# A change to a kernel

A Trainium2 kernel in raw Bass. Each change is traced through the code before it is run; then its result is given, and at the end why.

## The inputs

From the reference program:

~~~python
kernel_name = 'mk_xattn_ffn_d2_seqx_r4_0f9454'
~~~

The reference program's inputs, by name, type and shape:

~~~text
x: float32 [1, 2048, 256]
ctx_1024: float32 [1, 1601, 256]
L0_xattn_Wq: float32 [256, 128]
L0_xattn_Wk: float32 [256, 128]
L0_xattn_Wv: float32 [256, 128]
L0_xattn_Wo: float32 [128, 256]
L0_xattn_bo: float32 [256]
L0_xattn_Wfc: float32 [256, 256]
L0_xattn_ln_gamma: float32 [256]
L0_xattn_ln_beta: float32 [256]
L0_ffn_router_w: float32 [8, 256]
L0_ffn_expert_bias: float32 [8]
L0_ffn_w1: float32 [8, 512, 256]
L0_ffn_w3: float32 [8, 512, 256]
L0_ffn_w2: float32 [8, 256, 512]
L0_ffn_sw1: float32 [2, 512, 256]
L0_ffn_sw3: float32 [2, 512, 256]
L0_ffn_sw2: float32 [2, 256, 512]
L1_xattn_Wq_c: float32 [256, 256]
L1_xattn_bq_c: float32 [256]
L1_xattn_Wk_s: float32 [256, 256]
L1_xattn_bk_s: float32 [256]
L1_xattn_Wv_s: float32 [256, 256]
L1_xattn_bv_s: float32 [256]
L1_xattn_Wq_s: float32 [256, 256]
L1_xattn_bq_s: float32 [256]
L1_xattn_Wk_c: float32 [256, 256]
L1_xattn_bk_c: float32 [256]
L1_xattn_Wv_c: float32 [256, 256]
L1_xattn_bv_c: float32 [256]
L1_xattn_Wg: float32 [256, 512]
L1_xattn_bg: float32 [256]
L1_ffn_gate_W: float32 [8, 256]
L1_ffn_expert_W: float32 [8, 256, 256]
L1_ffn_out_W: float32 [256, 256]
~~~

## The kernel

This version passes the check below. Parts that the changes do not touch are left out, as marked.

~~~python
import concourse.bass as bass
from concourse import mybir
from contextlib import ExitStack
F32 = mybir.dt.float32
F32R = mybir.dt.float32r
I32 = mybir.dt.int32
ALU = mybir.AluOpType
ACT = mybir.ActivationFunctionType
AX = mybir.AxisListType.X
ds = bass.ds
P = 128
D = 256
DC = D // P
S = 2048
NT = S // P
C = 1601
NC = -(-C // P)
CP = NC * P
HA = 128
E = 8
NSH = 2
F = 512
EPS = 1e-5
# ... lines 24 to 29 stand in the diff
        with eng.Fori(0, main // 2) as j:
            body(j * 2, 0, True)
            body(j * 2 + 1, 1, True)
    for i in range(main, n):
        body(i, i % 2, i + 2 < n)
def fours(eng, n, body):
    with eng.Fori(0, n // 4 - 1) as j:
# ... lines 37 to 40 left out
def pairs3(eng, n, body):
    main = (n - 3) // 2 * 2
    with eng.Fori(0, main // 2) as j:
# ... lines 44 to 47 left out
def turns(eng, n, body):
# ... lines 49 to 54 left out
def build(nc, A, out):
    top = ExitStack()
    with top:
        def sb(ctx, name, shape, dt=F32):
            return ctx.enter_context(nc.sbuf_tensor(name, shape, dt))
# ... lines 60 to 62 left out
        wide = top.enter_context(nc.psum_tensor("wide", [P, 4 * 512], F32))
# ... lines 64 to 76 left out
        XT_hi, XT_lo = split_pair(top, "XT", [P, DC, S])
        free_sems = [nc.alloc_semaphore(f"signal{i}") for i in range(140)]
        stored_results = nc.alloc_semaphore("stored_results")
# ... lines 80 to 88 left out
        def start_loads(sp):
            for dst, dram, sem in waiting_loads:
                sp.dma_start(dst, dram.rearrange("(c p) n -> p c n", p=P)).then_inc(sem, 16)
# ... lines 92 to 99 left out
        def row_statistics(dve, src, st):
            def partial(g):
                for i in range(4 * g, 4 * g + 4):
                    dve.bn_stats(out=stats[:, 6 * i:6 * i + 6], in_=src[:, D * i:D * i + D]).then_inc(st, 1)
# ... lines 104 to 120 left out
        def request_shared(ctx, tag, e, raw):
            loaded = sems(ctx, f"{tag}ld1 {tag}ld3 {tag}ld2")
            for k, w in enumerate(("w1T", "w3T", "w2T")):
# ... lines 124 to 130 stand in the diff
                sil = sb(ctx, tag + "sil", [P, 2, 512])
                gate = sb(ctx, tag + "gate", [P, 2, 512])
                g_hi, g_lo = split_pair(ctx, tag + "g", [P, FC, 512])
                xn = sb(ctx, "xn2", [P, TB * D])
                rest = sb(ctx, "rest", [P, (NT - NC) * D])
                (hd, sd, gd, ghi, glo, yd, yf) = sems(ctx, " ".join(tag + s for s in "hd sd gd ghi glo yd yf".split()))
                gathered = sems(ctx, "gathered0 gathered1 gathered2 gathered3")
                (routed_added, stat, inv, normal, turned, t_high, t_low, next_high, next_low) = sems(
                    ctx, "routed_added s1stat s1inv s1normal s1turned s1t_high s1t_low next_high next_low")
                results = [wide[:, 512 * (t // 2) + D * (t % 2):512 * (t // 2) + D * (t % 2) + D] for t in range(TB)]
# ... lines 141 to 149 left out
                    return slice(i * D, (i + 1) * D)
                def back(k, i):
# ... lines 152 to 171 stand in the diff
                        mean, var = MV[:, 2 * b * TB:2 * (b + 1) * TB:2], MV[:, 2 * b * TB + 1:2 * (b + 1) * TB:2]
                        pool.wait_ge(stat, 2 * TB * (b + 1))
                        pool.tensor_scalar(r, var, EPS, None, ALU.add).then_inc(inv, 1)
                        pool.wait_ge(inv, 4 * b + 1)
                        pool.tensor_tensor(r, r, mhalf[:, 0:TB], ALU.pow).then_inc(inv, 1)
                        pool.wait_ge(inv, 4 * b + 2)
# ... lines 178 to 188 stand in the diff
                    def silu(b, c):
                        act.wait_ge(hd, b * FC + c + 1)
# ... lines 191 to 194 left out
                    def normalise(b):
# ... lines 196 to 198 left out
                        for t in range(TB):
                            i = b * TB + t
                            act.activation(xn[:, tile(t)], X[:, tile(i)], ACT.Identity, bias=SHIFT[:, i:i + 1],
                                           scale=RSTD[:, i:i + 1]).then_inc(normal, 1)
                    def next_weight(k):
                        act.wait_ge(raw_loaded[k], 16)
                        act.activation(Wt_hi[:, k, :], raw[:, k * DC * D:(k + 1) * DC * D], ACT.Copy).then_inc(next_high, 1)
                    def token_high(b, h):
                        x = slice((b * TB + 2 * h) * P, (b * TB + 2 * h + 2) * P)
                        act.wait_ge(turned, 2 * b + h + 1)
                        act.activation(XT_hi[:, :, x], turning[h].rearrange("p (c n) -> p c n", c=DC),
                                       ACT.Copy).then_inc(t_high, 1)
                    for b in range(NB):
                        for c in range(FC):
# ... lines 213 to 215 left out
                            elif b:
# ... lines 217 to 223 left out
                    hi(NB - 1, FC - 1)
                    for h in range(2):
                        token_high(NB - 2, h)
                @blk.vector
                def _(dve):
# ... lines 229 to 235 left out
                    def lo(b, c):
                        dve.wait_ge(ghi, b * FC + c + 1)
# ... lines 238 to 244 stand in the diff
                                if k:
                                    dve.wait_ge(routed_added, 8 * b + 4 * h + t + 1)
                                dve.scalar_tensor_tensor(out=X[:, tile(i)], in0=back(k, i), scalar=w12[:, k, i:i + 1],
                                                         in1=X[:, tile(i)], op0=ALU.mult, op1=ALU.add).then_inc(routed_added, 1)
                    def add_result(b):
                        dve.wait_ge(yd, b + 1)
                        dve.wait_ge(routed_added, 8 * b + 8)
                        for t in range(TB):
                            x = X[:, tile(b * TB + t)]
                            dve.tensor_tensor(x, x, results[t], ALU.add).then_inc(yf, 1)
                    def partial(b, h):
                        for t in (2 * h, 2 * h + 1):
                            i = b * TB + t
                            dve.wait_ge(yf, i + 1)
                            dve.bn_stats(out=stats[:, 6 * i:6 * i + 6], in_=X[:, tile(i)]).then_inc(stat, 1)
                    def aggregate(b):
                        dve.wait_ge(stat, 2 * TB * b + TB)
                        for i in range(b * TB, (b + 1) * TB):
                            dve.bn_aggr(out=MV[:, 2 * i:2 * i + 2], in_=stats[:, 6 * i:6 * i + 6]).then_inc(stat, 1)
                    def next_weight(k):
                        dve.wait_ge(next_high, k + 1)
                        dve.tensor_tensor(Wt_lo[:, k, :], raw[:, k * DC * D:(k + 1) * DC * D], Wt_hi[:, k, :].bitcast(F32),
                                          ALU.subtract).then_inc(next_low, 1)
                    def token_low(b, h):
                        x = slice((b * TB + 2 * h) * P, (b * TB + 2 * h + 2) * P)
                        dve.wait_ge(t_high, 2 * b + h + 1)
                        dve.tensor_tensor(XT_lo[:, :, x], turning[h].rearrange("p (c n) -> p c n", c=DC),
                                          XT_hi[:, :, x].bitcast(F32), ALU.subtract).then_inc(t_low, 1)
                    for b in range(NB):
                        for c in range(FC):
                            gated(b, c)
                            if c:
                                lo(b, c - 1)
                            elif b:
                                lo(b - 1, FC - 1)
                            if b >= 2 and c < 2:
                                token_low(b - 2, c)
                            if b and c == 1:
                                add_result(b - 1)
                                partial(b - 1, 0)
                            if b and c == 2:
                                partial(b - 1, 1)
                                aggregate(b - 1)
                            if b and c == 0:
                                next_weight(b - 1)
                            if c >= 2:
                                add_routed(b, c - 2)
                    lo(NB - 1, FC - 1)
                    for h in range(2):
                        token_low(NB - 2, h)
                    add_result(NB - 1)
                @blk.tensor
                def _(pe):
                    def hidden(b, c):
# ... lines 299 to 302 left out
                        for which in range(2):
                            for k in range(DC):
                                m = mm3(pe, banks[2 * (c % 2) + which][:, :], up(w_hi, which, k, c),
                                        up(w_lo, which, k, c), XT_hi[:, k, x], XT_lo[:, k, x], k == 0, k == DC - 1)
                        m.then_inc(hd, 1)
                    def result(b, c):
                        if c == 0 and b:
                            pe.wait_ge(yf, TB * b)
                        pe.wait_ge(glo, b * FC + c + 1)
                        for t in range(TB):
                            m = mm3(pe, results[t], g_hi[:, c, t * P:(t + 1) * P], g_lo[:, c, t * P:(t + 1) * P],
                                    down(w_hi, c), down(w_lo, c), c == 0 and t % 2 == 0, c == FC - 1 and t % 2 == 1)
                        if c == FC - 1:
                            m.then_inc(yd, 1)
                    def turn(b, h):
                        pe.wait_ge(normal, b * TB + 2 * h + 2)
# ... lines 319 to 325 left out
                    for b in range(NB):
                        for c in range(FC):
# ... lines 328 to 333 left out
                            elif b:
                                result(b - 1, FC - 2 + c)
                    result(NB - 1, FC - 2)
# ... lines 337 to 351 stand in the diff
            def down(t, par, m):
                o = 2 * DC * F + m * D
# ... lines 354 to 356 left out
            def two(t):
                return t.rearrange("p (c n) -> p c n", c=DC)
# ... lines 359 to 365 stand in the diff
                loaded, split_done, rows_in_done = (l0, l1, l2), (w0, w1, w2), (xl0, xl1)
                def load(sp, j, first):
                    e = sp.value_load(table[0:1, 0:1] if first else table[0:1, ds(j, 1)], min_val=0, max_val=E + 1)
                    for k, w in enumerate(("w1T", "w3T", "w2T")):
                        if not first:
                            sp.wait_ge(split_done[k], j)
                        sp.dma_start(raw[:, piece(k)].rearrange("p (c n) -> p c n", n=F if k < 2 else D),
                                     A[w][ds(e, 1), :, :].rearrange("a (c p) n -> p (a c) n", p=P)).then_inc(loaded[k], 16)
                def gather(pool, j):
                    if j >= 2:
                        pool.wait_ge(td, j + 1)
                    for t in range(RB):
                        pool.indirect_dma_start(xr[:, j % 2, t, :], None, rows_in[:, :],
                                                bass.IndirectOffsetOnAxis(ap=lists[:, RB * j + t:RB * j + t + 1], axis=0))\
                            .then_inc(rows_in_done[j % 2], 16)
                def split_high(act, j, par, k):
                    act.wait_ge(loaded[k], 16 * (j + 1))
                    act.activation(w_hi[:, par, piece(k)], raw[:, piece(k)], ACT.Copy).then_inc(whi, 1)
                def split_low(dve, j, par, k):
                    dve.wait_ge(whi, j * 3 + k + 1)
                    dve.tensor_tensor(w_lo[:, par, piece(k)], raw[:, piece(k)], w_hi[:, par, piece(k)].bitcast(F32),
# ... lines 387 to 393 left out
                def row_transposes(pe, j, par, half, bank):
                    pe.wait_ge(rows_in_done[par], 16 * RB * (half + 1))
                    for c in range(DC):
                        for t in range(RB):
                            o = c * RT + t * P
                            m = pe.transpose(bank[:, o:o + P], xr[:, par, t, c * P:(c + 1) * P], ident[:, :])
                    m.then_inc(td, 1)
                with ExitStack() as ctx:
# ... lines 402 to 408 stand in the diff
                    def constant(n):
# ... lines 410 to 416 stand in the diff
                    scan_a, scan_b = (sb(ctx, n, [P, 8 + NT, E]) for n in ("scan_a", "scan_b"))
# ... lines 418 to 424 stand in the diff
                    ones = sb(ctx, "ones", [P, P], F32R)
                    below = sb(ctx, "below", [P, P], F32R)
                    hot_r = [t[:, 0, 0:NT * P].rearrange("p (i n) -> p i n", n=P) for t in (w_hi, w_lo)]
                    hot_c = [t[:, 0, NT * P:NT * (P + NL)].rearrange("p (i n) -> p i n", n=NL) for t in (w_hi, w_lo)]
                    (s_whi, s_wlo, hd, sd, gd, ghi, glo, yd, yf) = sems(
                        ctx, " ".join("s0" + s for s in "whi wlo hd sd gd ghi glo yd yf".split()))
                    (made, known, whole, ch, counted, ranked, far, near, weighed, placed, tabled, hot0, hot1, listing) = sems(
                        ctx, "made known whole ch counted ranked far near weighed placed tabled hot0 hot1 listing")
                    hots = (hot0, hot1)
                    results = [wide[:, 512 * (t // 2) + D * (t % 2):512 * (t // 2) + D * (t % 2) + D] for t in range(TB)]
                    counts, spare = wide[:, 1024:1536], wide[:, 1536:2048]
                    within, totals = (counts[:, o:o + NT * E].rearrange("p (i e) -> p i e", e=E) for o in (0, NT * E))
                    blk = ctx.enter_context(nc.Block())
                    def on_e(t, n=NT):
                        return t.unsqueeze(2).to_broadcast([P, n, E])
# ... lines 440 to 446 stand in the diff
                        for b in range(NB):
                            sp.dma_start(rows_in[b * 512:(b + 1) * 512, :].rearrange("(i p) d -> p i d", p=P),
                                         Fx[:, b * TB * D:(b + 1) * TB * D].rearrange("p (i d) -> p i d", d=D))\
                              .then_inc(rows_stored, 16)
                        sp.wait_ge(tabled, 1)
                        sp.wait_ge(s_wlo, 3)
                        load(sp, 0, True)
                    @blk.gpsimd
                    def _(pool):
                        pool.iota(rank_i.rearrange("p (i e) -> p i e", e=E), pattern=[[0, NT], [-1, E]], base=E,
                                  channel_multiplier=0).then_inc(made, 1)
                        pool.iota(lim_i.rearrange("p (i e) -> p i e", e=E), pattern=[[0, E], [RT, E]], base=0,
                                  channel_multiplier=0).then_inc(made, 1)
                        pool.iota(tl_i.rearrange("p (i e) -> p i e", e=E), pattern=[[1, NR], [0, E]], base=0,
# ... lines 461 to 467 stand in the diff
                        pool.memset(scan_b[:, 0:8, :], 0.0).then_inc(known, 1)
                        pool.memset(tiles_a[:, 0:9], 0.0).then_inc(known, 1)
                        pool.memset(tiles_b[:, 0:8], 0.0).then_inc(known, 1)
                        pool.memset(te[:, NR:NR + 1], float(E + 1)).then_inc(known, 1)
                        pool.wait_ge(whole, 1)
                        pool.affine_select(out=below[:, :], in_=ones[:, :].bitcast(F32), compare_op=ALU.is_gt, fill=0.0,
                                           base=0, pattern=[[1, P]], channel_multiplier=-1).then_inc(known, 1)
# ... lines 475 to 477 left out
                        pool.wait_ge(rows_stored, 16 * NB)
                        pool.wait_ge(listed, 1)
                        gather(pool, 0)
                        gather(pool, 1)
                    @blk.scalar
                    def _(act):
                        for k in range(3):
                            act.wait_ge(loads[k], 16)
                            act.activation(w_hi[:, 1, piece(k)], raw[:, piece(k)], ACT.Copy).then_inc(s_whi, 1)
# ... lines 487 to 510 left out
                    def _(dve):
# ... lines 512 to 534 left out
                        def link(ins):
                            links[0] += 1
                            ins.then_inc(ch, 1)
                            dve.wait_ge(ch, links[0])
# ... lines 539 to 553 left out
                        def tiles_ahead():
                            dve.wait_ge(ranked, 1)
                            link(dve.tensor_copy(scan_a[:, 9:8 + NT, :], totals[:, 0:NT - 1, :]))
                            link(dve.tensor_tensor(scan_b[:, 8:, :], scan_a[:, 8:, :], scan_a[:, 7:7 + NT, :], ALU.add))
                            link(dve.tensor_tensor(scan_a[:, 8:, :], scan_b[:, 8:, :], scan_b[:, 6:6 + NT, :], ALU.add))
                            link(dve.tensor_tensor(scan_b[:, 8:, :], scan_a[:, 8:, :], scan_a[:, 4:4 + NT, :], ALU.add))
                            link(dve.tensor_tensor(scan_a[:, 8:, :], scan_b[:, 8:, :], scan_b[:, 0:NT, :], ALU.add))
                        def experts_ahead():
                            link(dve.tensor_tensor(count_e[:, :], scan_a[:, 7 + NT, :], totals[:, NT - 1, :], ALU.add))
                            link(dve.tensor_tensor(cmp8[:, :, :], on_e(count_e[:, :], E), lim, ALU.is_gt))
                            link(dve.reduce_sum(tiles_a[:, 9:9 + E], cmp8[:, :, :], AX))
                            link(dve.tensor_tensor(tiles_b[:, 8:], tiles_a[:, 8:], tiles_a[:, 7:8 + E], ALU.add))
                            link(dve.tensor_tensor(tiles_a[:, 8:], tiles_b[:, 8:], tiles_b[:, 6:7 + E], ALU.add))
                            link(dve.tensor_tensor(tiles_b[:, 8:], tiles_a[:, 8:], tiles_a[:, 4:5 + E], ALU.add))
                        def places():
                            first, end = tiles_b[:, 8:8 + E], tiles_b[:, 9:9 + E]
                            link(dve.tensor_tensor(scan_b[:, 8:, :], scan_a[:, 8:, :], within, ALU.add))
                            link(dve.scalar_tensor_tensor(out=slot[:, :, :], in0=first.unsqueeze(1).to_broadcast([P, NT, E]),
                                                          scalar=float(RT), in1=scan_b[:, 8:, :], op0=ALU.mult, op1=ALU.add))
# ... lines 573 to 581 stand in the diff
                            end = tiles_b[:, 9:9 + E]
                            link(dve.tensor_tensor(tl, end.unsqueeze(1).to_broadcast([P, NR, E]), tl, ALU.is_le))
                            link(dve.reduce_sum(te[:, 0:NR], tl, AX))
                            link(dve.tensor_scalar(te[:, 0:NR], te[:, 0:NR], float(E - 1), None, ALU.min))
                            dve.tensor_copy(table[:, :], te[:, :]).then_inc(tabled, 1)
                        def mixing_weights():
                            dve.wait_ge(near, 1)
                            link(dve.tensor_scalar(tm[:, :], ex[:, :], 1.0, None, ALU.add))
                            link(dve.reciprocal(w12[:, 0, :], tm[:, :]))
                            dve.tensor_tensor(w12[:, 1, :], ex[:, :], w12[:, 0, :], ALU.mult).then_inc(weighed, 1)
                        def first_choices(i0):
                            if i0 == 0:
                                dve.wait_ge(placed, 1)
                            for i in range(i0, i0 + 4):
# ... lines 596 to 602 stand in the diff
                                if c:
                                    lo(b, c - 1)
                                elif b:
# ... lines 606 to 632 left out
                    def _(pe):
                        pe.sem_inc(td, 2)
# ... lines 635 to 682 left out
                        result(NB - 1, FC - 1)
                with ExitStack() as ctx:
                    sil = sb(ctx, "rsil", [P, 2, RT])
                    gate = sb(ctx, "rgate", [P, 2, RT])
                    g_hi, g_lo = split_pair(ctx, "rg", [P, FC, RT])
                    ys = sb(ctx, "rys", [P, 2, RB * D])
                    (hd, sd, gd, ghi, glo, yd, ye, ysf) = sems(ctx, "r_hd r_sd r_gd r_ghi r_glo r_yd r_ye r_ysf")
                    tbank = banks[2]
                    blk = ctx.enter_context(nc.Block())
                    def over_tiles(eng, body):
                        body(0, 0, 0, True)
                        with eng.Fori(0, NP) as k:
# ... lines 695 to 697 left out
                    def _(sp):
                        with sp.Fori(0, NP) as k:
                            load(sp, k * 2 + 1, False)
                            load(sp, k * 2 + 2, False)
                        load(sp, NR, False)
                    @blk.gpsimd
                    def _(pool):
# ... lines 705 to 717 stand in the diff
                        def silu(j, c):
                            act.wait_ge(hd, j * FC + c + 1)
                            act.activation(sil[:, c % 2, :], banks[c % 2][:, 0:RT], ACT.Silu).then_inc(sd, 1)
# ... lines 721 to 740 left out
                    def _(dve):
                        def gated(j, c):
                            dve.wait_ge(glo, j * FC + c + 1)
                            dve.wait_ge(sd, j * FC + c + 1)
                            dve.tensor_tensor(gate[:, c % 2, :], sil[:, c % 2, :], banks[c % 2][:, RT:2 * RT],
                                              ALU.mult).then_inc(gd, 1)
                        def lo(j, c):
# ... lines 748 to 757 stand in the diff
                            split_low(dve, j + 1, 1 - par, 0)
# ... lines 759 to 765 stand in the diff
                            rows_low(dve, j + 1, 1 - par, tbank[:, :])
                            gated(j, 3)
                            lo(j, 2)
# ... lines 769 to 775 stand in the diff
                        pe.sem_inc(gd, 2)
                        pe.sem_inc(ye, 1)
                        def hidden(j, par, c):
                            pe.wait_ge(gd, j * FC + c + 1)
                            for which in range(2):
                                for k in range(DC):
                                    m = mm3(pe, banks[c % 2][:, which * RT:(which + 1) * RT], up(w_hi, par, which, k, c),
                                            up(w_lo, par, which, k, c), x_hi[:, par, k, :], x_lo[:, par, k, :],
                                            k == 0, k == DC - 1)
                            m.then_inc(hd, 1)
                        def result(j, par, c):
# ... lines 787 to 790 left out
                            for t in range(RB):
                                m = mm3(pe, wide[:, 512 * t:512 * t + D], g_hi[:, c, t * P:(t + 1) * P],
                                        g_lo[:, c, t * P:(t + 1) * P], down(w_hi, par, c), down(w_lo, par, c),
# ... lines 794 to 809 left out
                            hidden(j, par, 3)
                            result(j, par, 1)
# ... lines 812 to 818 stand in the diff
                t_in = sb(ctx, tag + "tin", [P, 4 * D]) if keep is not None else xn
                st, ve, rs, ns, xe, xo, td, hd, ld, kd = sems(
# ... lines 821 to 834 left out
                def _(dve):
# ... lines 836 to 845 left out
                    def low(i, q, more):
                        dve.wait_ge(hd, i + 1)
                        dve.tensor_tensor(XT_lo[:, :, ds(i * P, P)],
                                          banks[q][:, 0:D].rearrange("p (c n) -> p c n", c=DC),
                                          XT_hi[:, :, ds(i * P, P)].bitcast(F32), ALU.subtract).then_inc(ld, 1)
# ... lines 851 to 856 left out
                def _(pe):
                    pe.sem_inc(ld, 4)
# ... lines 859 to 921 left out
        def first_attention(Q_hi, Q_lo, scale, K_hi, K_lo, V_hi, V_lo, wof, router, Fx, XT_hi, XT_lo, LG, on_sync):
            nq, nk, nk_cols = NT, NC, C
            G = -(-nk // 4)
# ... lines 925 to 927 left out
            with ExitStack() as ctx:
# ... lines 929 to 1076 left out
                def _(pool):
                    def on_four(t):
                        return t.unsqueeze(1).to_broadcast([P, 4, D])
                    def inverse(j, mv, r, h, stat, inv):
                        pool.wait_ge(stat, 2 * j + 2)
                        pool.tensor_scalar(r[:, j:j + 1], mv[:, 2 * j + 1:2 * j + 2], EPS, None, ALU.add).then_inc(inv, 1)
                        pool.wait_ge(inv, 3 * j + 1)
                        pool.tensor_tensor(r[:, j:j + 1], r[:, j:j + 1], mhalf[:, 0:1], ALU.pow).then_inc(inv, 1)
                        pool.wait_ge(inv, 3 * j + 2)
                        pool.tensor_scalar(h[:, j:j + 1], mv[:, 2 * j:2 * j + 1], r[:, j:j + 1], -1.0, ALU.mult,
                                           ALU.mult).then_inc(inv, 1)
# ... lines 1088 to 1115 left out
                def _(dve):
# ... lines 1117 to 1147 left out
                    def partial(j, src, after, stat):
                        dve.wait_ge(after, j + 1)
                        dve.bn_stats(out=stats[:, 6 * j:6 * j + 6], in_=tokens(src, j)).then_inc(stat, 1)
# ... lines 1151 to 1153 left out
                    def token_low(j):
                        x = slice(j * P, (j + 1) * P)
                        dve.wait_ge(high_done, j + 1)
                        dve.tensor_tensor(XT_lo[:, :, x], jb[:, D:2 * D].rearrange("p (c n) -> p c n", c=DC),
                                          XT_hi[:, :, x].bitcast(F32), ALU.subtract).then_inc(low_done, 1)
                    def keep_logits(j):
                        dve.wait_ge(logits_done, j + 1)
                        dve.tensor_tensor(LG[:, j, :], jb[:, 0:E], BIASE, ALU.add).then_inc(kept, 1)
# ... lines 1162 to 1194 left out
        def cross_phase(raw, raw_loaded, folded_dram, Wt_hi, Wt_lo, K_hi, K_lo, rows_f, scores_f):
            qd = nc.dram_tensor("queries", (P, 2 * DC, S), F32R, kind="Internal").ap()
            scale = D ** -0.5
            G, NB = 4, S // 512
# ... lines 1199 to 1202 left out
            with ExitStack() as ctx:
# ... lines 1204 to 1271 left out
                UNITS = ([(k, b, x) for b in range(2) for k, x in (("q", 0), ("q", 1), ("k", 0), ("k", 1), ("v", 0), ("v", 1))]
# ... lines 1273 to 1303 left out
                def _(sp):
                    sp.dma_start(rawg, A["L1_xattn_WgT"].rearrange("(c p) n -> p c n", p=P)).then_inc(rawg_loaded, 16)
                    sp.dma_start(rt_raw[:, :].rearrange("p (c n) -> p c n", c=DC),
                                 A["L1_ffn_gate_WT"].rearrange("(c p) n -> p c n", p=P)).then_inc(rt_loaded, 16)
                    sp.wait_ge(wks_low, 2)
                    sp.dma_start(EW, folded_dram.rearrange("p (e n) -> p e n", e=2)).then_inc(folded_loaded, 16)
                    for j in range(NT + 3):
                        if real(j - 3):
                            i = j - 3
                            sp.wait_ge(out_done, i + 1)
                            sp.dma_start(out[0, i * P:(i + 1) * P, :], X[:, tile(i)]).then_inc(stored, 16)
                    sp.wait_ge(stored, 16 * NT)
                @blk.tensor
                def _(pe):
                    def unit(u):
                        kind, b, x = UNITS[u]
# ... lines 1320 to 1556 left out
                def _(act):
                    def unit(u):
                        kind, b, x = UNITS[u]
# ... lines 1560 to 1667 left out
                    act.wait_ge(raw_loaded[3], 16)
                    act.activation(wqs[0], two(raw[:, 3 * 512:4 * 512]), ACT.Copy).then_inc(wqs_high, 1)
# ... lines 1670 to 1678 left out
                    for i in range(1, nq_s):
# ... lines 1680 to 1687 left out
                        if i in (2, 4):
                            k = i // 2 - 1
                            act.wait_ge(raw_loaded[4 + k], 16)
                            act.activation((wks, wvs)[k][0], two(raw[:, (4 + k) * 512:(5 + k) * 512]), ACT.Copy).then_inc(wks_high, 1)
# ... lines 1692 to 1707 left out
                    for j in range(1, NT + 3):
# ... lines 1709 to 1730 left out
                        if j == 1:
# ... lines 1732 to 1734 left out
                            for hi, src in ((g_hi, rawg), (wa_hi, two(EW[:, 0, :])), (ewb[0], two(EW[:, 1, :])),
                                            (rt_hi, two(rt_raw[:, :]))):
                                act.activation(hi, src, ACT.Copy).then_inc(late_high, 1)
# ... lines 1738 to 1742 left out
                def _(pool):
                    four = slice(12, 16)
                    r, h = RSTD[:, four], SHIFT[:, four]
                    pool.iota(row_i[:, :], pattern=[[P, NC]], base=0, channel_multiplier=1).then_inc(row_known, 1)
# ... lines 1747 to 1758 left out
                    def link(ins):
                        steps[0] += 1
                        ins.then_inc(tent_step, 1)
                        pool.wait_ge(tent_step, steps[0])
                    def tents_of(i):
                        n = len(touching[i])
                        d, m = apart[:, 0:n * P], apart_m[:, 0:n * P]
                        link(pool.iota(apart_m[:, 0:P].bitcast(I32), pattern=[[2 * C, P]], base=2 * C * P * i + C - S,
                                       channel_multiplier=0))
# ... lines 1768 to 1798 left out
                    def inverse(i):
                        pool.wait_ge(stat, 2 * i + 2)
                        one = RSTD[:, i:i + 1]
                        pool.tensor_scalar(one, MV[:, 2 * i + 1:2 * i + 2], EPS, None, ALU.add).then_inc(inv, 1)
                        pool.wait_ge(inv, 3 * i + 1)
                        pool.tensor_tensor(one, one, mhalf[:, 0:1], ALU.pow).then_inc(inv, 1)
                        pool.wait_ge(inv, 3 * i + 2)
                        pool.tensor_scalar(SHIFT[:, i:i + 1], MV[:, 2 * i:2 * i + 1], one, -1.0, ALU.mult, ALU.mult).then_inc(inv, 1)
# ... lines 1807 to 1839 left out
                def _(dve):
                    def unit(u):
                        kind, b, x = UNITS[u]
# ... lines 1843 to 1857 left out
                    def token_low(h):
                        x = token_half(h)
                        dve.wait_ge(t_high3, h + 1)
                        dve.tensor_tensor(XT_lo[:, :, x], turning[h].rearrange("p (c n) -> p c n", c=DC),
                                          XT_hi[:, :, x].bitcast(F32), ALU.subtract).then_inc(t_low3, 1)
# ... lines 1863 to 1882 left out
                    def finish(i, sem, parts, dst, bv):
# ... lines 1884 to 1985 left out
                    dve.tensor_tensor(wqs[1], two(raw[:, 3 * 512:4 * 512]), wqs[0].bitcast(F32), ALU.subtract).then_inc(wqs_low, 1)
# ... lines 1987 to 2038 left out
                    for j in range(1, NT + 3):
# ... lines 2040 to 2088 left out
                        if j == 1:
                            for k, (hi, lo, src) in enumerate(((g_hi, g_lo, rawg), (wa_hi, wa_lo, two(EW[:, 0, :])), (*ewb, two(EW[:, 1, :])),
                                                               (rt_hi, rt_lo, two(rt_raw[:, :])))):
                                dve.wait_ge(late_high, k + 1)
                                dve.tensor_tensor(lo, src, hi.bitcast(F32), ALU.subtract).then_inc(late_low, 1)
                        if t:
                            if j >= 3:
                                dve.wait_ge(turned, j - 2)
                                dve.wait_ge(mixed, j - 2)
                            finish(j - 1, C_, rsum_c[:, j - 1, :], c2s[:, (j - 1) % 2, :], BV_S)
# ... lines 2099 to 2105 stand in the diff
            shared_raw = sb(ph, "sraw", [P, 2 * DC * F + F // P * D])
            p0 = ph.enter_context(ExitStack())
            Wb_hi, Wb_lo = split_pair(p0, "W0", [P, 2080])
# ... lines 2109 to 2118 left out
            with ExitStack() as ctx:
                raw = sb(ctx, "raw0", [P, 2080])
# ... lines 2121 to 2132 left out
                def _(sp):
                    for name in wnames:
                        o, kc, n = spec0[name]
                        sp.dma_start(part_of(raw, o, kc, n), A[name].rearrange("(c p) n -> p c n", p=P)).then_inc(ldw, 16)
                    for c in range(DC):
                        sp.dma_start(ctf[:, c, 0:C], A["ctxT"][c * P:(c + 1) * P, :]).then_inc(ldc, 16)
# ... lines 2139 to 2142 left out
                    for t, name in ((GAMMA, "L0_xattn_ln_gamma"), (BETA, "L0_xattn_ln_beta"), (BV_S, "L1_xattn_bv_s"),
                                    (BV_C, "L1_xattn_bv_c"), (BG, "L1_xattn_bg"), (BIASE, "L0_ffn_expert_bias")):
                        sp.dma_start(t, A[name].partition_broadcast(P)).then_inc(ldv, 16)
                    sp.wait_ge(ldv, 16 * 6)
                @blk.scalar
                def _(act):
# ... lines 2149 to 2161 left out
                    act.activation(Wb_hi[:, 0:nw + 2 * P], raw[:, 0:nw + 2 * P], ACT.Copy).then_inc(hi, 1)
# ... lines 2163 to 2178 left out
                def _(pool):
# ... lines 2180 to 2182 left out
                    pool.affine_select(out=ident[:, :], in_=ident[:, :], compare_op=ALU.not_equal, fill=1.0, base=0,
                                       pattern=[[-1, P]], channel_multiplier=1).then_inc(z, 1)
# ... lines 2185 to 2271 left out
            static_pass("kv0", NC, CT_hi, CT_lo, v_products, v_hi, v_lo, (k_products, k_hi, k_lo))
            loaded = request_shared(ph, "s0", E, shared_raw)
            first_attention(Q_hi, Q_lo, HA ** -0.5, K_hi, K_lo, V_hi, V_lo, w0("Wof"), w0("L0_ffn_router_wT"), Fx,
                            XT_hi, XT_lo, LG, start_loads)
            p0.close()
            W = DC * F * 2 + F // P * D
            two_experts_hi, two_experts_lo = split_pair(ph, "expert_w", [P, 2 * W])
            w_hi, w_lo = (t[:, :].rearrange("p (b w) -> p b w", b=2) for t in (two_experts_hi, two_experts_lo))
# ... lines 2280 to 2289 stand in the diff
    "L0_ffn_router_w", "L1_xattn_Wq_c", "L1_xattn_Wk_s", "L1_xattn_Wv_s", "L1_xattn_Wq_s", "L1_xattn_Wk_c",
    "L1_xattn_Wv_c", "L1_xattn_Wg", "L1_ffn_gate_W", "L1_ffn_out_W")}}
_IN_COLUMNS = ("L0_xattn_bo", "L1_xattn_bq_c", "L1_xattn_bk_s", "L1_xattn_bq_s", "L1_xattn_bk_c")
def kernel(**inputs):
# ... lines 2294 to 2309 left out
    for name, a in laid_out.items():
        arrays[name] = _np.ascontiguousarray(a)
        aps[name] = nc.dram_tensor(name, a.shape, _mybir.dt.from_np(a.dtype), kind="ExternalInput").ap()
# ... lines 2313 to 2316 left out
~~~

## The check

Each version is built for the chip and then run in the instruction-level simulator with its race detector on. The run must end, and the outputs must be finite and agree with the reference within bounds. A version can fail by a data race, a semaphore race, a deadlock, NaN or inf, wrong values, a read of memory that it has not written, or a refusal by the build. The simulator fills memory that was never written with NaN and refuses most reads of bytes that still belong to an earlier tile.

## Change 1, to the kernel above

~~~diff
--- before.py
+++ after.py
@@ -24,6 +24,7 @@
 BIG = 3.0e38
 RT = 256
 NR = (2 * S + E * (RT - 1)) // RT
+NL = RT // P * (NR + 1)
 def pairs(eng, n, body):
     main = (n - 2) // 2 * 2
     if main > 0:
@@ -124,7 +125,7 @@
                 waiting_loads.append((raw[:, k * DC * F:(k + 1) * DC * F].rearrange("p (c n) -> p c n", n=F if k < 2 else D),
                                       A[w][e], loaded[k]))
             return loaded
-        def closing_expert(raw, w_hi, w_lo, XT_hi, XT_lo, w12, pos, rows_out, first_back, second_back, raw_loaded, Wt_hi, Wt_lo):
+        def closing_expert(raw, w_hi, w_lo, XT_hi, XT_lo, w12, back_lists, rows_back, first_back, second_back, raw_loaded, Wt_hi, Wt_lo):
             tag = "s1"
             NB, FC, TB = S // 512, F // P, 4
             with ExitStack() as ctx:
@@ -152,20 +153,28 @@
                     if k == 0:
                         return first_back[:, tile(i)]
                     return second_back[:, tile(i)] if i < NC else rest[:, tile(i - NC)]
+                def load_back(sp, b):
+                    def load(dst, k, i, n):
+                        r = 1 + k * S + i * P
+                        sp.dma_start(dst.rearrange("p (i d) -> p i d", d=D),
+                                     rows_back[r:r + n * P, :].rearrange("(i p) d -> p i d", p=P)).then_inc(gathered[b], 16)
+                    i, n = b * TB, TB
+                    load(first_back[:, i * D:(i + n) * D], 0, i, n)
+                    n = min(n, NC - i)
+                    load(second_back[:, i * D:(i + n) * D], 1, i, n)
+                    if n < TB:
+                        load(rest[:, 0:(TB - n) * D], 1, i + n, TB - n)
                 @blk.sync
                 def _(sp):
+                    sp.wait_ge(stored_results, 16 * RT // P * NR)
+                    for b in range(NB):
+                        load_back(sp, b)
                     for k, name in enumerate(("L1_xattn_Wq_cT", "L1_xattn_Wk_cT", "L1_xattn_Wv_cT", "L1_xattn_Wq_sT",
                                               "L1_xattn_Wk_sT", "L1_xattn_Wv_sT")):
                         sp.dma_start(raw[:, k * DC * D:(k + 1) * DC * D].rearrange("p (c n) -> p c n", c=DC),
                                      A[name].rearrange("(c p) n -> p c n", p=P)).then_inc(raw_loaded[k], 16)
                 @blk.gpsimd
                 def _(pool):
-                    def gather(b):
-                        for i in range(b * TB, (b + 1) * TB):
-                            for k in range(2):
-                                pool.indirect_dma_start(back(k, i), None, rows_out[:, :],
-                                                        bass.IndirectOffsetOnAxis(ap=pos[:, k, i:i + 1], axis=0))\
-                                    .then_inc(gathered[b], 16)
                     def inverse(b):
                         four = slice(b * TB, (b + 1) * TB)
                         r, h = RSTD[:, four], SHIFT[:, four]
@@ -178,11 +187,8 @@
                         pool.tensor_tensor(h, mean, r, ALU.mult).then_inc(inv, 1)
                         pool.wait_ge(inv, 4 * b + 3)
                         pool.tensor_scalar(h, h, -1.0, None, ALU.mult).then_inc(inv, 1)
+                    scatter_back(pool, NR - 1, raw[:, 0:RT // P * D], rows_back, back_lists)
                     for b in range(NB - 1):
-                        gather(b)
-                    inverse(0)
-                    gather(NB - 1)
-                    for b in range(1, NB - 1):
                         inverse(b)
                 @blk.scalar
                 def _(act):
@@ -238,7 +244,7 @@
                         dve.tensor_tensor(g_lo[:, c, :], gate[:, c % 2, :], g_hi[:, c, :].bitcast(F32),
                                           ALU.subtract).then_inc(glo, 1)
                     def add_routed(b, h):
-                        dve.wait_ge(gathered[b], 16 * 2 * TB)
+                        dve.wait_ge(gathered[b], 16 * (2 if (b + 1) * TB <= NC else 3))
                         for k in range(2):
                             for t in range(2):
                                 i = b * TB + 2 * h + t
@@ -337,15 +343,19 @@
                     turn(NB - 2, 0)
                     turn(NB - 2, 1)
                     result(NB - 1, FC - 1)
-        def experts(raw, loads, w_hi, w_lo, XT_hi, XT_lo, Fx, LG, w12, pos, table):
+        def scatter_back(pool, j, src, rows_back, back_lists):
+            for t in range(RT // P):
+                c = RT // P * j + t
+                pool.indirect_dma_start(rows_back[:, :], bass.IndirectOffsetOnAxis(ap=back_lists[:, c:c + 1], axis=0),
+                                        src[:, t * D:(t + 1) * D], None).then_inc(stored_results, 16)
+        def experts(raw, loads, w_hi, w_lo, XT_hi, XT_lo, Fx, LG, w12, lists, back_lists, table):
             NB, FC, TB = S // 512, F // P, 4
             W = DC * F * 2 + FC * D
             RB = RT // P
             NP = (NR - 1) // 2
-            NL = RB * (NR + 1)
             assert NR == 2 * NP + 1 and E * RT >= S
             rows_in = nc.dram_tensor("token_rows", (S, D), F32, kind="Internal").ap()
-            rows_out = nc.dram_tensor("routed_results", (NR * RT, D), F32, kind="Internal").ap()
+            rows_back = nc.dram_tensor("results_by_token", (1 + 2 * S, D), F32, kind="Internal").ap()
             def up(t, par, which, c, m):
                 o = which * DC * F + c * F + m * P
                 return t[:, par, o:o + P]
@@ -359,7 +369,6 @@
             with ExitStack() as outer:
                 xr = sb(outer, "rxr", [P, 2, RB, D])
                 x_hi, x_lo = split_pair(outer, "rx", [P, 2, DC, RT])
-                lists = sb(outer, "lists", [P, NL], mybir.dt.uint32)
                 (l0, l1, l2, xl0, xl1, td, xhi, xlo, whi, w0, w1, w2) = sems(
                     outer, "r_l0 r_l1 r_l2 r_xl0 r_xl1 r_td r_xhi r_xlo r_whi r_w0 r_w1 r_w2")
                 (listed, rows_stored) = sems(outer, "listed rows_stored")
@@ -402,7 +411,7 @@
                     sil = sb(ctx, "s0sil", [P, 2, 512])
                     gate = sb(ctx, "s0gate", [P, 2, 512])
                     g_hi, g_lo = split_pair(ctx, "s0g", [P, FC, 512])
-                    NI = NT * E + E * E + NR * E + P + NL + NT
+                    NI = NT * E + E * E + NR * E + P + NL + 2 * NT
                     ints = sb(ctx, "ints", [P, NI], I32)
                     floats = xr[:, :, :, :].rearrange("p b t d -> p (b t d)")[:, 0:NI]
                     o = [0]
@@ -410,7 +419,7 @@
                         o[0] += n
                         return ints[:, o[0] - n:o[0]], floats[:, o[0] - n:o[0]]
                     (rank_i, rank), (lim_i, lim), (tl_i, tl), (lane_i, lane), (chunk_i, chunk), (ids_i, ids) = (
-                        constant(n) for n in (NT * E, E * E, NR * E, P, NL, NT))
+                        constant(n) for n in (NT * E, E * E, NR * E, P, NL, 2 * NT))
                     rank, lim, tl = (t.rearrange("p (i e) -> p i e", e=E) for t in (rank, lim, tl))
                     t3, LG2, oh1, oh2, slot = (sb(ctx, n, [P, NT, E]) for n in ("t3", "LG2", "oh1", "oh2", "slot"))
                     chosen = sb(ctx, "chosen", [P, NT, E], F32R)
@@ -418,7 +427,8 @@
                     tiles_a, tiles_b = (sb(ctx, n, [P, 8 + E + 1]) for n in ("tiles_a", "tiles_b"))
                     m1, m2, tm, dd, ex = (sb(ctx, n, [P, NT]) for n in ("m1", "m2", "tm", "dd", "ex"))
                     posf, row, base = (sb(ctx, n, [P, 2 * NT]) for n in ("posf", "row", "base"))
-                    lane_u = sb(ctx, "lane_u", [P, 2 * NT], mybir.dt.uint32)
+                    pos_u, lane_u = (sb(ctx, n, [P, 2 * NT], mybir.dt.uint32) for n in ("pos_u", "lane_u"))
+                    list_u = sb(ctx, "list_u", [P, NL], mybir.dt.uint32)
                     count_e = sb(ctx, "count_e", [P, E])
                     cmp8 = sb(ctx, "cmp8", [P, E, E])
                     te = sb(ctx, "te", [P, NR + 1])
@@ -440,7 +450,7 @@
                     def one_hot(eng, k, i):
                         m = k * NT + i
                         eng.tensor_scalar(hot_r[k][:, i, :], lane, row[:, m:m + 1], None, ALU.is_equal).then_inc(hots[k], 1)
-                        eng.tensor_scalar(hot_c[k][:, i, :], chunk, base[:, m:m + 1], ids[:, i:i + 1], ALU.is_equal,
+                        eng.tensor_scalar(hot_c[k][:, i, :], chunk, base[:, m:m + 1], ids[:, m:m + 1], ALU.is_equal,
                                           ALU.mult).then_inc(hots[k], 1)
                     @blk.sync
                     def _(sp):
@@ -461,7 +471,8 @@
                                   channel_multiplier=0).then_inc(made, 1)
                         pool.iota(lane_i, pattern=[[1, P]], base=0, channel_multiplier=0).then_inc(made, 1)
                         pool.iota(chunk_i, pattern=[[P, NL]], base=0, channel_multiplier=0).then_inc(made, 1)
-                        pool.iota(ids_i, pattern=[[P, NT]], base=0, channel_multiplier=1).then_inc(made, 1)
+                        pool.iota(ids_i.rearrange("p (k i) -> p k i", k=2), pattern=[[S, 2], [P, NT]], base=1,
+                                  channel_multiplier=1).then_inc(made, 1)
                         pool.wait_ge(made, 6)
                         pool.tensor_copy(floats[:, :], ints[:, :]).then_inc(known, 1)
                         pool.memset(scan_a[:, 0:9, :], 0.0).then_inc(known, 1)
@@ -573,9 +584,8 @@
                             for k, oh in enumerate((oh1, oh2)):
                                 link(dve.tensor_tensor(t3[:, :, :], oh[:, :, :], slot[:, :, :], ALU.mult))
                                 link(dve.reduce_sum(posf[:, k * NT:(k + 1) * NT], t3[:, :, :], AX))
-                            link(dve.tensor_copy(pos[:, :, :].rearrange("p k i -> p (k i)"), posf[:, :]))
-                            link(dve.tensor_scalar(lane_u[:, :], pos[:, :, :].rearrange("p k i -> p (k i)"), P - 1, None,
-                                                   ALU.bitwise_and))
+                            link(dve.tensor_copy(pos_u[:, :], posf[:, :]))
+                            link(dve.tensor_scalar(lane_u[:, :], pos_u[:, :], P - 1, None, ALU.bitwise_and))
                             link(dve.tensor_copy(row[:, :], lane_u[:, :]))
                             dve.tensor_tensor(base[:, :], posf[:, :], row[:, :], ALU.subtract).then_inc(placed, 1)
                         def tabulate():
@@ -596,7 +606,9 @@
                                 one_hot(dve, 0, i)
                         def lists_known():
                             dve.wait_ge(listing, 1)
-                            dve.tensor_copy(lists[:, :], spare[:, 0:NL]).then_inc(listed, 1)
+                            link(dve.tensor_scalar(list_u[:, :], spare[:, 0:NL], float(S - 1), None, ALU.add))
+                            dve.tensor_copy(back_lists[:, :], spare[:, 0:NL])
+                            dve.tensor_scalar(lists[:, :], list_u[:, :], S - 1, None, ALU.bitwise_and).then_inc(listed, 1)
                         for b in range(NB):
                             for c in range(FC):
                                 gated(b, c)
@@ -705,13 +717,12 @@
                         pool.sem_inc(ysf, 2)
                         gather(pool, 2)
                         gather(pool, 3)
-                        for j in range(NR):
+                        for j in range(NR - 1):
                             pool.wait_ge(ye, j + 1 + 1)
-                            pool.dma_start(rows_out[j * RT:(j + 1) * RT, :].rearrange("(t p) d -> p t d", p=P),
-                                           ys[:, j % 2, :].rearrange("p (t d) -> p t d", d=D)).then_inc(stored_results, 16)
+                            scatter_back(pool, j, ys[:, j % 2, :], rows_back, back_lists)
                             if j + 4 <= NR:
                                 gather(pool, j + 4)
-                            pool.wait_ge(stored_results, 16 * (j + 1))
+                            pool.wait_ge(stored_results, 16 * RB * (j + 1))
                             pool.sem_inc(ysf, 1)
                     @blk.scalar
                     def _(act):
@@ -748,10 +759,10 @@
                             dve.wait_ge(ghi, j * FC + c + 1)
                             dve.tensor_tensor(g_lo[:, c, :], gate[:, c % 2, :], g_hi[:, c, :].bitcast(F32),
                                               ALU.subtract).then_inc(glo, 1)
-                        def results(j, par):
+                        def results(j, dst):
                             dve.wait_ge(yd, j + 1)
                             dve.wait_ge(ysf, j + 1)
-                            dve.tensor_copy(ys[:, par, :].rearrange("p (t d) -> p t d", d=D),
+                            dve.tensor_copy(dst.rearrange("p (t d) -> p t d", d=D),
                                             wide[:, 0:512 * RB].rearrange("p (t n) -> p t n", n=512)[:, :, 0:D]).then_inc(ye, 1)
                         def tile(j, par, half, first):
                             gated(j, 0)
@@ -759,7 +770,7 @@
                             gated(j, 1)
                             lo(j, 0)
                             if not first:
-                                results(j - 1, 1 - par)
+                                results(j - 1, ys[:, 1 - par, :])
                             split_low(dve, j + 1, 1 - par, 1)
                             gated(j, 2)
                             lo(j, 1)
@@ -769,7 +780,7 @@
                             split_low(dve, j + 1, 1 - par, 2)
                             lo(j, 3)
                         over_tiles(dve, tile)
-                        results(NR - 1, 0)
+                        results(NR - 1, raw[:, 0:RB * D])
                     @blk.tensor
                     def _(pe):
                         pe.sem_inc(glo, 2)
@@ -812,7 +823,7 @@
                         over_tiles(pe, tile)
                         result(NR - 1, 0, FC - 2)
                         result(NR - 1, 0, FC - 1)
-            return rows_out
+            return rows_back
         def ingest(tag, XT_hi, XT_lo, keep=None, statistics=True):
             with ExitStack() as ctx:
                 xn = keep if keep is not None else sb(ctx, tag + "xn", [P, 4 * D])
@@ -2099,7 +2110,7 @@
         folded_dram = nc.dram_tensor("folded_weights", (P, 2 * DC * D), F32, kind="Internal").ap()
         with ExitStack() as ph:
             w12 = sb(ph, "w12", [P, 2, NT])
-            pos = sb(ph, "pos", [P, 2, NT], mybir.dt.uint32)
+            lists, back_lists = (sb(ph, n, [P, NL], mybir.dt.uint32) for n in ("lists", "back_lists"))
             table = sb(ph, "table", [P, NR + 1], I32)
             LG = sb(ph, "LG", [P, NT, E])
             Fx = sb(ph, "Fx", [P, NT * D])
@@ -2280,10 +2291,10 @@
             Wt_hi, Wt_lo = (t[:, 0:3 * DC * D].rearrange("p (k n) -> p k n", k=3) for t in (two_experts_hi, two_experts_lo))
             K_hi, K_lo = (t[:, 2 * W - DC * S:2 * W].rearrange("p (c s) -> p c s", c=DC) for t in (two_experts_hi, two_experts_lo))
             assert 3 * DC * D <= 2 * W - DC * S
-            rows_out = experts(shared_raw, loaded, w_hi, w_lo, XT_hi, XT_lo, Fx, LG, w12, pos, table)
+            rows_back = experts(shared_raw, loaded, w_hi, w_lo, XT_hi, XT_lo, Fx, LG, w12, lists, back_lists, table)
             rows_f = sb(ph, "rows_f", [P, NC * D])
             raw_loaded = sems(ph, "wq_c_loaded wk_c_loaded wv_c_loaded wq_s_loaded wk_s_loaded wv_s_loaded")
-            closing_expert(shared_raw, w_hi[:, 1, :], w_lo[:, 1, :], XT_hi, XT_lo, w12, pos, rows_out, Fx, rows_f, raw_loaded,
+            closing_expert(shared_raw, w_hi[:, 1, :], w_lo[:, 1, :], XT_hi, XT_lo, w12, back_lists, rows_back, Fx, rows_f, raw_loaded,
                            Wt_hi, Wt_lo)
             cross_phase(shared_raw, raw_loaded, folded_dram, Wt_hi, Wt_lo, K_hi, K_lo, rows_f, Fx)
 _HOST_TRANSPOSED = {"L0_xattn_WoT": "L0_xattn_Wo", **{n + "T": n for n in (
~~~

### Trace

1. The hunks in the diff's order.
 - `NL` becomes module level.
 - `closing_expert` takes `back_lists, rows_back`; `load_back` on the sync queue replaces four groups of indirect gathers; `scatter_back(pool, NR - 1, raw...)` is added; the `inverse` loop is flattened.
 - The `gathered[b]` target becomes 32 or 48.
 - `scatter_back` is new; `experts` gets `lists, back_lists`; `rows_back` has 1+2S rows.
 - `lists` moves to the outer scope.
 - `ids` grows to 2*NT; `pos_u` and `list_u` are added.
 - `one_hot` takes `ids[:, m:m+1]`; the iota has base 1 and a step of S per choice.
 - `pos_u` replaces `pos`; `lists_known` writes two lists.
 - The pool loop runs NR-1 tiles with two scatters each.
 - `results(j, dst)` takes a destination, and the last one goes to `raw[:, 0:512]`.
 - Return value and call arguments change.

2. Constants. NR = (4096 + 8*255)//256 = 23, NP = 11, NL = 2*24 = 48, the same value as the old `RB * (NR + 1)`. NT = 16, NC = 13, NB = TB = 4. NI = 128+64+184+128+48+32 = 584, while `floats` views xr with 2*2*256 = 1024 columns. `hot_c` ends at 16*176 = 2816, inside W = 3072. All fit.

3. List values. `pattern=[[S, 2], [P, NT]], base=1, channel_multiplier=1` gives ids[p, 16k+i] = 1 + p + 128i + 2048k, and m = k*NT+i selects that column. Range 1 to 4096. Slots without a token stay 0. For v = 1, v + 2047 = 2048, and `& 2047` gives token 0. For v = 2049, 4096 gives 0. For v = 4096, 6143 & 2047 = 2047. For v = 0 it gives 2047, an existing token. The gather stays inside 2048 rows and the scatter inside 4097.

4. Do ids above 2047 survive F32R? `hot_c` lives in w_hi and w_lo. The old ids needed 11 significant bits; 4095 needs 12. The products are with 1, and each list entry has at most one nonzero term, so only rounding of the operand matters. The Trainium skill does not give the width of float32r. The hi/lo pairs multiplied three ways suggest about half of fp32's 24 bits per part, for which 12 bits suffice. This stays a risk without a printed line that breaks it.

5. `lists_known`. `link(...)` waits until list_u has landed before the bitwise_and. The copy to back_lists carries no increment, and the next vector instruction carries `listed`. The linked instruction and the copy read `spare`, wide columns 1536 to 2047, after `listing`; the expert's `results` use only columns 0 to 1023. The pool first reads back_lists in the following Block, after `listed` and that Block's end. The integer `bitwise_and` has the same form as the old lane_u line. The conversions are exact below 2^24.

6. Pool loop. `pool.sem_inc(ysf, 2)`; j = 0 waits ye >= 2 (one seeded by PE, one from results(0)), issues two scatters of ys[:, 0], and `wait_ge(stored_results, 32)` precedes the ysf increment to 3. Middle j = 10: wait for 16*2*11 = 352, so both parts have landed. Last j = 21: wait for 704, ysf reaches 24. results(22) needs ysf >= 23, which is met after j = 20. Gathers run while j + 4 <= 23, that is to j = 19, as before. No wait goes unmet.

7. results(22) into `raw[:, 0:512]`. Who else touches those columns? `load(sp, NR, False)` fills raw; ACT's `split_high` reads piece 0 and increments whi; `split_low(dve, j + 1, 1 - par, 0)` for j = 22 waits for whi and reads it. `over_tiles(dve, tile)` finishes before `results(NR - 1, ...)` on the same queue, so the ACT read and the load are ordered before the write, and DVE's own read is covered by the wait on `yd` in `results`. The view is 512 columns as [2, 256], fitting the source.

8. Closing scatter. It reads raw in the next Block, with no explicit ye wait. The printed loads of `raw` in that Block likewise cross its boundary, and the Block's exit code is not printed. Within the Block, the overwriting loads follow `sp.wait_ge(stored_results, 16 * RT // P * NR)` = 16*256//128*23 = 736. The scatters bring 704 + 32 = 736. The source is therefore read before raw is overwritten, and the full count means all rows have landed.

9. `load_back`. b = 0: rows 1 to 512 and 2049 to 2560, two DMAs, 32. b = 2: i = 8, n = min(4, 5) = 4, two DMAs. b = 3: i = 12, n = min(4, 1) = 1; second_back tile 12, then `rest` tiles 0 to 2 from i = 13, three DMAs, 48. The wait gives 2 for 4, 8, 12 <= 13 and 3 for 16. `back` reads `rest[:, tile(i - NC)]`, the same places. Every token has one first and one second choice, so rows 1 to 4096 are all written; row 0 is never loaded.

10. Can the scatters race? Real rows are unique. Row 0 takes all padding: 5888 - 4096 = 1792 slots. A partly or wholly empty tile writes row 0 many times in one DMA, and its t = 0 and t = 1 DMAs may be in flight together. The Trainium skill's DMA page says repeated indices leave one writer's data, and asks for unique indices. Nobody reads row 0, so values are safe. Between tiles, the stored_results wait orders them. Whether the detector reports two unordered scatters to that row, or treats each as covering `rows_back[:, :]`, is not settled by a printed line: it is the open danger. The shared semaphore is waited on only at the full total of both.

11. Remaining places. In closing, `inverse` keeps b = 0, 1, 2 with the same inv counts. The raw weight loads start later but still signal `raw_loaded`, on which ACT waits; the scatter depends on none of them, so there is no cycle. Persistent space grows by 192+192-128 = 256 bytes, plus small temporaries; the total cannot be formed. The scatter's operands are SBUF to DRAM on the pool queue with uint32 offsets of [P, 1], and the order (out, out_offset, in, in_offset) is right.

12. Weighing. Indices, counts and lifetimes agree. The riskiest new access is the pair of scatters meeting in row 0; its data goes unread, and `stored_results` at 736 orders every read of the useful rows. Second is the 12-bit id in F32R. Neither is a certain failure, so a pass is forecast, with a data race as the main alternative.

Verdict before the run: it passes the check (chance of passing: 64 in 100).

### Result

The version failed with a data race.

~~~text
RaceCondition: Single-core race (core 0)
WRITE(results_by_token) without proper synchronization with prior op WRITE(results_by_token) that updates stored_results to 176, but this WRITE only waited on stored_results >= 160. Both are SDMA packets (numbered per (queue, engine) ring, over the whole run, in the order their producers registered them): prior is packets on SWDGE queue 0 (qPoolDynamic) engines 6,7,8,9,10,11,12,13,14,15 (#28 on engine 0); current is packets on SWDGE queue 0 (qPoolDynamic) engines 0,1,2,3,4,5,6,7,8,9,10,11,12,13,14,15 (#29 on engine 0): the two DMAs spray these bytes over their engines differently (or the simul [cut]
Prior Instruction I-4736 :  PL DMACopy out=[dt.float32@results_by_token_set:[[256, 4097], [1, 256]]] in=[dt.float32@rys_set+512:[[1024, 128], [1, 256]], dt.uint32@back_lists_set+10:[[48, 128], [1, 1]], R[Pool_last_index_4734]] queue=qPoolDynamic mode=Copy oob_is_err=True cce_op=AluOpType.bypass single_packet=False ant_dge_precooked=False  update:S[stored_results]+=16
Current Instruction I-4739 :  PL DMACopy out=[dt.float32@results_by_token_set:[[256, 4097], [1, 256]]] in=[dt.float32@rys_set+768:[[1024, 128], [1, 256]], dt.uint32@back_lists_set+11:[[48, 128], [1, 1]], R[Pool_last_index_4737]] queue=qPoolDynamic mode=Copy oob_is_err=True cce_op=AluOpType.bypass single_packet=False ant_dge_precooked=False  update:S[stored_results]+=16
~~~

## Trying a fix

Step 10 found it: the padding slots meet in row 0. Counts 176 and 160 belong to columns 10 and 11 of `back_lists`, both scatters of tile 5; the second waited only for tile 4. The message is cut. `scatter_back` must order every pair, tile 22's included.

~~~diff
--- before.py
+++ after.py
@@ -347,4 +347,6 @@
             for t in range(RT // P):
                 c = RT // P * j + t
+                if c:
+                    pool.wait_ge(stored_results, 16 * c)
                 pool.indirect_dma_start(rows_back[:, :], bass.IndirectOffsetOnAxis(ap=back_lists[:, c:c + 1], axis=0),
                                         src[:, t * D:(t + 1) * D], None).then_inc(stored_results, 16)
~~~

Before column c the pool now waits for 16 * c, the full count of every earlier scatter, so only one is in flight; column 11 waits for 176. Columns 0 to 45 still total 736, and each wait needs only earlier scatters, so no deadlock or space change follows. Repeats of row 0 inside one DMA stay unread. The 12-bit ids in F32R, or another race behind this one, remain the risk, but a pass is likelier. Chance of passing: 85 in 100.

The patched version passed the check.

The run confirms that a wait before each scatter but the first removes the reported race with no deadlock and correct outputs; the patched version was not run on a chip. The patch cures the unordered writes and gives up the overlap of a tile's two scatters; in the tile loop, `gather(pool, j + 4)` is also issued later. The wait inside `scatter_back` covers the closing tile too, but no run tested that pair alone. Repeats of row 0 inside one DMA remain.

## Why change 1 failed

The deciding rule comes from the Trainium skill's page "DMA: Bandwidth & Descriptors": the writes of two DMAs are ordered by waiting for the first one's full completion count before the second is issued, and sharing a queue or an engine does not order them.

Before the change each tile was one plain DMA into its own rows of `rows_out`, so no two of them shared a byte.

By the code, a chip run of the failing version keeps its results: row 0 is never read.

The trace in hindsight. Step 10 went wrong in its weighing. It saw that the two scatters of a tile "may be in flight together" and meet in row 0, then answered "Nobody reads row 0, so values are safe" and left the race as "the open danger", not settled by a printed line.

That answers for values only. The check lists a data race as a failure in its own right, and two unordered writes to the same bytes are one, read or not.

Step 12's "Neither is a certain failure" was false, and counting would have shown it. If no tile had padding in both halves, padding could lie only in the second halves of the eight experts' last tiles, at most 8 * 128 = 1024 slots. Step 10 had counted 1792, so some tile must have padding in both halves, and `scatter_back` had no wait between them.

The counts in steps 6 and 8 (32, 352, 704, 736) recount correctly. The F32R doubt in step 4 was no fault that the runs showed: the patched version keeps the same ids and passed.

To carry over. When padding slots of several indirect scatters share one dump row, check that a completion wait stands between each two scatters that can both write that row, because unordered writes to that row fail the race check even if nothing reads it.
